# A change to a kernel

A Trainium2 kernel in raw Bass. Each change is traced through the code before it is run; then its result is given, and at the end why.

## The inputs

From the reference program:

~~~python
kernel_name = 'mk_gnn_resnorm_d4_gnn_r8_07f14a'
~~~

The reference program's inputs, by name, type and shape:

~~~text
x: float32 [12500, 64]
src: int32 [200000]
dst: int32 [200000]
edge_weight: float32 [200000]
edge_weight1: float32 [200000, 1]
L0_gnn_W1: float32 [64, 128]
L0_gnn_b1: float32 [128]
L0_gnn_W2: float32 [128, 64]
L0_gnn_b2: float32 [64]
L0_gnn_W3: float32 [64, 128]
L0_gnn_b3: float32 [128]
L0_gnn_W4: float32 [128, 64]
L0_gnn_b4: float32 [64]
L1_gnn_W1: float32 [128, 128]
L1_gnn_b1: float32 [128]
L1_gnn_Wt: float32 [1, 128]
L1_gnn_bt: float32 [128]
L1_gnn_W2: float32 [128, 128]
L1_gnn_b2: float32 [128]
L2_gnn_W1: float32 [64, 64]
L2_gnn_b1: float32 [64]
L2_gnn_W2: float32 [64, 64]
L2_gnn_b2: float32 [64]
L2_gnn_Wl: float32 [64, 64]
L2_gnn_bl: float32 [64]
L3_gnn_W1: float32 [3, 64, 64]
L3_gnn_b1: float32 [3, 64]
L3_gnn_gamma: float32 [3, 64]
L3_gnn_beta: float32 [3, 64]
L3_gnn_W2: float32 [3, 64, 64]
L3_gnn_b2: float32 [3, 64]
~~~

## The kernel

This version passes the check below. Parts that the changes do not touch are left out, as marked.

~~~python
from contextlib import ExitStack
import concourse.bass as bass
from concourse import mybir
ALU = mybir.AluOpType
ACT = mybir.ActivationFunctionType
AX = mybir.AxisListType
F32 = mybir.dt.float32
BF16 = mybir.dt.bfloat16
I32 = mybir.dt.int32
U32 = mybir.dt.uint32
P = 128
N = 12500
E = 200000
F = 64
H = 128
J = -(-N // P)
NPAD = J * P
U = 14
S = 4
# ... lines 20 to 23 left out
C = 7
NC = J // C
# ... lines 26 to 29 left out
CTURNS = NC // 2
CW = C * P // 2
KIND = ["wide", "narrow", "wide_skip", "residual", "conv", "conv_out", "gin", "gin", "gin"]
# ... lines 33 to 44 left out
class Tally:
    def __init__(self, sem):
        self.sem, self.base, self.n = sem, 0, 0
    def up(self, ins, by=1):
        ins.then_inc(self.sem, by)
        self.n += by
        return ins
    def value(self):
        return self.base + self.n
    def enter(self, i, per_turn):
        self.start, self.per_turn = self.base + self.n, per_turn
        self.base, self.n = self.start + i * per_turn, 0
    def leave(self, turns):
        assert self.n == self.per_turn, (self.n, self.per_turn)
        self.base, self.n = self.start + turns * self.per_turn, 0
def gnn_program(nc, x_nodes, src_cols, dst_cols, weight_cols, time_cols, src_row, first_row, before, weights, out):
    with ExitStack() as ctx:
# ... lines 62 to 65 left out
        def sem(name):
            return ctx.enter_context(nc.semaphore(name))
# ... lines 68 to 84 left out
        ps_main = psum("ps_main", [P, 4, 512])
        ps_out = psum("ps_out", [P, 2, 512])
        ps_last = psum("ps_last", [P, 2, 512])
        x_cur = sb("x_cur", [P, J * F])
        own = sb("own", [P, J * F])
        big = sb("big", [P, NPAD])
# ... lines 91 to 100 left out
        node_idx = sb("node_idx", [P, J + 2 * C], U32)
        node_pos = sb("node_pos", [P, J], U32)
        nidx = sb("nidx", [P, 2, C], U32)
        agg = sb("agg", [P, 2, C * F])
        z = sb("z", [P, 2, C * F])
        tmp = sb("tmp", [P, C * F])
        zT = sb("zT", [F, C * P])
        hT = sb("hT", [P, C * P])
# ... lines 109 to 118 left out
        dinv = sb("dinv", [P, J])
# ... lines 120 to 124 left out
        ident = sb("ident", [P, P])
# ... lines 126 to 132 left out
        earlier = sb("earlier", [P, 2, U1])
# ... lines 134 to 138 left out
        dst_lo, dst_hi, src_lo, src_hi = (big[:, q * T // 2:(q + 1) * T // 2].bitcast(BF16) for q in range(4))
        dst_i = big[:, 2 * T:3 * T].bitcast(I32)
        src_i = big[:, 3 * T:4 * T].bitcast(I32)
        col_f = big[:, 4 * T:5 * T]
        col_i = col_f.bitcast(I32)
        HOT = U * P
        hot_lo = big[:, 5 * T:5 * T + HOT].bitcast(BF16).rearrange("p (h u c) -> p h u c", h=2, u=U)
        hot_hi = big[:, 5 * T + HOT:5 * T + HOT + U * J].bitcast(BF16).rearrange("p (h u c) -> p h u c", h=2, u=U)
# ... lines 147 to 149 left out
        rows_t = big[:, 0:2 * W1G].rearrange("p (h c) -> p h c", h=2)
        hid = big[:, 2 * W1G:4 * W1G].rearrange("p (h c) -> p h c", h=2)
        merged = big[:, 4 * W1G:4 * W1G + 2 * W1G].rearrange("p (h c) -> p h c", h=2)
        src_b = big[:, 4 * W1G + 2 * W1G:4 * W1G + 4 * W1G].bitcast(I32).rearrange("p (h c) -> p h c", h=2)
        t_emb = big[:, 4 * W1G + 4 * W1G:4 * W1G + 5 * W1G]
        arg = big[:, 4 * W1G + 5 * W1G:4 * W1G + 6 * W1G]
        sums1 = own[:, 0:2 * W1G].rearrange("p (h c) -> p h c", h=2)
        same = own[:, 2 * W1G:2 * W1G + 2 * W1G].rearrange("p (h u c) -> p h u c", h=2, u=U1)
        scratch = own[:, 2 * W1G + 2 * W1G:2 * W1G + 3 * W1G]
        parts_s = big[:, 0:U1 * C * H].rearrange("p (k c) -> p k c", k=U1)
        parts_all = big[:, 0:U1 * C * H]
        part_sums = rows_flat[:, 0:U1 // 2 * C * H]
        agg1 = big[:, U1 * C * H:(U1 + 2) * C * H].rearrange("p (h c) -> p h c", h=2)
        dT = big[:, (U1 + 2) * C * H:(U1 + 3) * C * H]
        new_s = big[:, 2 * W1G:2 * W1G + 2 * C * H].rearrange("p (h c) -> p h c", h=2)
        new_t = big[:, 2 * W1G + 2 * C * H:2 * W1G + 4 * C * H].rearrange("p (h c) -> p h c", h=2)
        edges = own.rearrange("p (t q) -> p t q", q=4)
        digit = big[:, 0:T]
        time_i = big[:, 5 * T:6 * T]
        digit_hot, digit_sum, digit_tmp, digit_base = (big[:, 6 * T + q * P:6 * T + (q + 1) * P] for q in range(4))
        digit_col, digit_rank = sb("digit_col", [P, 1]), sb("digit_rank", [P, 1])
        move_idx, moving = idx[:, 0, 0:1], agg[:, 0, 0:4]
        out_of_order = sb("out_of_order", [P, 2])
        sort_flag = sb("sort_flag", [1, 1], I32)
        W = {}
        for name, (ap, shape, kind) in weights.items():
            W[name] = (sb("w_" + name, shape), ap, kind)
# ... lines 177 to 189 left out
        own_ready = sem("own_ready")
# ... lines 191 to 197 left out
        carry_in = sem("carry_in")
        carry_added = sem("carry_added")
        nidx_ready = sem("nidx_ready")
        agg_in = [sem("agg_in0"), sem("agg_in1")]
        z_ready = sem("z_ready")
        z_turned = sem("z_turned")
        zT_ready = sem("zT_ready")
        h_done = sem("h_done")
        hT_ready = sem("hT_ready")
        bn_var, bn_root, bn_ready = sem("bn_var"), sem("bn_root"), sem("bn_ready")
        o_taken = sem("o_taken")
        v_go, pe_go, act_go = sem("v_go"), sem("pe_go"), sem("act_go")
        o_done = sem("o_done")
        skip_ready = sem("skip_ready")
        ln_var, ln_root = sem("ln_var"), sem("ln_root")
        result_ready = sem("result_ready")
        result_out = sem("result_out")
        order_summed, flag_ready, copies_in = sem("order_summed"), sem("flag_ready"), sem("copies_in")
        s_step = Tally(sem("s_step"))
        cols_in, edges_in, unpacked, lines_out, again_in = sem("cols_in"), sem("edges_in"), sem("unpacked"), sem("lines_out"), sem("again_in")
        digit_ready, digit_used, digit_counted, digit_zeroed = sem("digit_ready"), sem("digit_used"), sem("digit_counted"), sem("digit_zeroed")
        rank_ready, edge_moved, edge_free = sem("rank_ready"), sem("edge_moved"), sem("edge_free")
        zeroed, fill_zeroed = sem("zeroed"), sem("fill_zeroed")
        x_ready, x_turned, xT_ready = sem("x_ready"), sem("x_turned"), sem("xT_ready")
        st_done, new_s_ready, new_t_ready = sem("st_done"), sem("new_s_ready"), sem("new_t_ready")
# ... lines 223 to 235 left out
        nidx1_ready, parts_in, parts_free = sem("nidx1_ready"), sem("parts_in"), sem("parts_free")
        agg1_in = [sem("agg1_in0"), sem("agg1_in1")]
        sd_turned, sd_ready, o1_done, o1_taken = sem("sd_turned"), sem("sd_ready"), sem("o1_done"), sem("o1_taken")
        parts_summed = sem("parts_summed")
        tmp_sum = sem("tmp_sum")
        block = ctx.enter_context(nc.Block())
        MATS = {0: (W["W1"][0], W["b1"][0], W["W2"][0]), 2: (W["W3"][0], W["b3"][0], W["W4"][0])}
        MATS[4] = (W["cW1"][0], W["cb1"][0], ident[0:F, 0:F])
        MATS[5] = (W["cW2"][0], W["cb2"][0], W["cWl"][0])
# ... lines 245 to 250 stand in the diff
        for name, (t, ap, kind) in W.items():
            LOADS.append((t[:], ap.partition_broadcast(P) if kind == "row" else ap))
        def if_unsorted(eng):
            eng.wait_ge(flag_ready, 1)
            return eng.If(eng.value_load(sort_flag[0:1, 0:1], min_val=0, max_val=1) > 0)
        @block.sync
        def _(sp):
            for dst, source in LOADS:
                sp.dma_start(dst, source).then_inc(inputs_in, 16)
# ... lines 260 to 282 left out
            def store_table(k):
                with sp.Fori(0, NC) as c:
                    sp.wait_ge(own_ready, c + NC * k + 1)
                    sp.dma_start(table_v[:, bass.ds(c * (C * F), C * F)], own[:, bass.ds(c * (C * F), C * F)]).then_inc(table_out, 16)
            def layer1():
                for h in range(2):
                    sp.sem_inc(s_out[h], 16)
                with sp.Fori(0, CTURNS) as i:
                    for h in range(2):
                        c = i * 2 + h
                        at = bass.ds(c * (C * H), C * H)
# ... lines 294 to 297 left out
                for h in range(2):
                    sp.wait_ge(s_out[h], 16 * CTURNS + 16)
                    sp.wait_ge(t_saved[h], 16 * CTURNS)
                    sp.wait_ge(t_out[h], 16 * C * CTURNS)
# ... lines 302 to 304 left out
                def load_group(m, h):
                    at = bass.ds(m * U1, U1)
# ... lines 307 to 309 left out
                    sp.dma_start(src_b[:, h, :], in_order["src_row"].rearrange("t p -> (t p)")[bass.ds(m * (U1 * P), U1 * P)]
                                 .partition_broadcast(P)).then_inc(edge_in[h], 16)
                    sp.dma_start(rows_t[:, h], fill_v[:, bass.ds(m * W1G, W1G)]).then_inc(edge_in[h], 16)
                def store_group(m, h):
                    sp.wait_ge(summed1, m + 1)
                    sp.dma_start(partial1_v[:, bass.ds(m * W1G, W1G)], sums1[:, h]).then_inc(stored1[h], 16)
# ... lines 316 to 331 left out
            with sp.Fori(0, NC) as c:
                for a in by_src_v:
                    sp.dma_start(a[:, bass.ds(c * (C * H), C * H)], zeros[:, 0:C * H]).then_inc(zeroed, 16)
            for k in range(PHASES):
# ... lines 336 to 338 left out
                with sp.Fori(0, TURNS) as i:
                    for s in range(S):
                        n = (i + TURNS * k) * S + s
                        sp.wait_ge(summed, n + S + 1)
                        sp.dma_start(partial_v[:, bass.ds((i * S + s) * (U * F), U * F)], rows[:, s]).then_inc(stored[s], 16)
# ... lines 344 to 346 left out
            with sp.Fori(0, NC) as c:
                at = bass.ds(c * (C * F), C * F)
                sp.wait_ge(result_ready, c + 1)
                sp.dma_start(out[:, at], x_cur[:, at]).then_inc(result_out, 16)
            sp.wait_ge(result_out, 16 * NC)
# ... lines 352 to 354 left out
            sp.wait_ge(zeroed, 16 * NC * U1)
            sp.wait_ge(fill_zeroed, 16 * G * len(ZERO_PHASES))
            sp.wait_ge(table_out, 16 * NC * PHASES)
# ... lines 358 to 360 left out
        def _(pool):
# ... lines 362 to 374 left out
            def gather_edges(k):
                pool.wait_ge(table_out, 16 * NC * (k + 1))
# ... lines 377 to 398 left out
            def gather_nodes(k):
                with pool.Fori(0, CTURNS) as i:
                    for h in range(2):
                        pool.wait_ge(nidx_ready, (i + (CTURNS + 1) * k) * 2 + h + 1)
                        pool.sem_inc(pool_go, 1)
                        for c in range(C):
# ... lines 405 to 407 left out
                            ).then_inc(agg_in[h], 16)
            def layer1():
# ... lines 410 to 440 left out
                pool.wait_ge(zeroed, 16 * NC * U1)
# ... lines 442 to 450 left out
                for h in range(2):
                    pool.wait_ge(s_out[h], 16 * CTURNS + 16)
                    pool.wait_ge(t_saved[h], 16 * CTURNS)
                    pool.wait_ge(t_out[h], 16 * C * CTURNS)
# ... lines 455 to 479 left out
                with pool.Fori(0, CTURNS) as i:
                    for h in range(2):
                        pool.wait_ge(nidx1_ready, i * 2 + h + 1)
                        pool.sem_inc(pool_go, 1)
                        for c in range(C):
                            pool.indirect_dma_start(
                                out=agg1[:, h, c * H:(c + 1) * H], out_offset=None, in_=partial1,
                                in_offset=bass.IndirectOffsetOnAxis(ap=nidx[:, h, c:c + 1], axis=0),
# ... lines 488 to 495 left out
        def _(pe):
            pe.wait_ge(order_summed, 1)
            pe.matmul(ps_last[0:1, 0, 0:1], out_of_order[:, 0:1], ones[:, 0:1], start=True, stop=True).then_inc(order_summed, 1)
            with if_unsorted(pe):
                for d in range(2):
                    pe.wait_ge(digit_zeroed, d + 1)
                    pe.matmul(ps_main[:, 0, 0:P], ones, digit_sum, start=True, stop=False, skip_group_check=True)
                    pe.sem_inc(digit_used, 1)
                    with pe.Fori(0, T) as t:
                        pe.wait_ge(digit_ready, t + (2 * T * d + 1))
                        pe.sem_inc(pe_go, 1)
                        pe.matmul(ps_main[:, 0, 0:P], ones, digit_hot, start=False, stop=False,
                                  skip_group_check=True).then_inc(digit_used, 1)
                    pe.matmul(ps_main[:, 0, 0:P], ones, digit_sum, start=False, stop=True,
                              skip_group_check=True).then_inc(digit_counted, 1)
                    with pe.Fori(0, T) as t:
                        pe.wait_ge(digit_ready, t + (2 * T * d + T + 1))
                        pe.sem_inc(pe_go, 1)
                        pe.matmul(ps_main[:, 1, 0:P], tri, digit_hot, start=True, stop=True)
                        pe.matmul(ps_main[:, 2, 0:P], ones, digit_hot, start=True, stop=True).then_inc(digit_counted, 1)
# ... lines 516 to 524 left out
            dst_counts, src_counts = ps_out[:, 0, 0:J], ps_out[:, 1, 0:J]
# ... lines 526 to 528 left out
            with pe.Fori(0, G // 2) as i:
                for h in range(2):
                    pe.wait_ge(hot_ready, i * 2 + h + 1)
                    pe.sem_inc(pe_go, 1)
# ... lines 533 to 537 left out
            def count_sources():
                clear(src_counts)
                pe.sem_inc(count_used, 2)
                with pe.Fori(0, G // 2) as i:
                    for h in range(2):
                        pe.wait_ge(count_ready, i * 2 + h + 1)
                        pe.sem_inc(pe_go, 1)
                        count(src_counts, h).then_inc(count_used, 1)
                close(src_counts).then_inc(src_counted, 1)
            def chain_carries(k):
                pe.wait_ge(summed, G * (k + 1) + S)
                pe.matmul(ps_last[:, 0, 0:F], chain, rows[:, S - 1, (U - 1) * F:U * F], start=True, stop=True).then_inc(carry_turned, 1)
            def transform_nodes(k):
# ... lines 551 to 585 stand in the diff
                            c = i * 2 + h
                            pe.wait_ge(hT_ready, c + (NC * (TURNED.index(k) + 1) + HT_EXTRA[k] + 1))
                            pe.wait_ge(o_taken, c + (NC * (k - 6) + 1))
                            pe.sem_inc(pe_go, 1)
                            for t in range(C):
                                ins = pe.matmul(ps_out[:, h, t * F:(t + 1) * F], bent[h][:, t * P:(t + 1) * P], second,
                                                start=True, stop=True)
                            ins.then_inc(o_done, 1)
            def layer1():
                for_s, for_t = W["eW1"][0][:, 0], W["eW1"][0][:, 1]
                def project(m, h, wait_free):
                    pe.wait_ge(x_ready, m + 1)
                    pe.sem_inc(pe_go, 1)
                    for c in range(C):
                        ins = pe.transpose(ps_out[0:F, c // 4, (c % 4) * P:(c % 4 + 1) * P],
                                           z[:, h, c * F:(c + 1) * F], ident[:])
                    ins.then_inc(x_turned, 1)
                    pe.wait_ge(xT_ready, m + 1)
                    if wait_free:
                        pe.wait_ge(new_s_ready, m)
                        pe.wait_ge(new_t_ready, m)
                    pe.sem_inc(pe_go, 1)
                    for c in range(C):
                        at = slice((c % 4) * P, (c % 4 + 1) * P)
                        pe.matmul(ps_main[:, c // 4, at], zT[:, c * P:(c + 1) * P], for_s, start=True, stop=True)
                        ins = pe.matmul(ps_main[:, 2 + c // 4, at], zT[:, c * P:(c + 1) * P], for_t, start=True, stop=True)
                    ins.then_inc(st_done, 1)
                project(0, 0, False)
                project(1, 1, True)
                with pe.Fori(1, CTURNS) as i:
                    for h in range(2):
                        project(i * 2 + h, h, True)
                pe.wait_ge(new_s_ready, NC)
                pe.wait_ge(new_t_ready, NC)
                pe.sem_inc(group1_done, 2)
                def merge_hidden(m, h):
                    pe.wait_ge(hid_ready, m + 1)
                    pe.wait_ge(same_ready, m + 1)
                    pe.sem_inc(pe_go, 1)
                    for u in range(U1):
                        ins = pe.matmul(ps_main[:, 2 * h + u // 4, (u % 4) * H:(u % 4 + 1) * H], same[:, h, u],
# ... lines 627 to 630 left out
                with pe.Fori(1, TURNS1) as i:
# ... lines 632 to 638 left out
                with pe.Fori(0, CTURNS) as i:
                    for h in range(2):
# ... lines 641 to 643 left out
                        pe.sem_inc(pe_go, 1)
                        for c in range(C):
                            at = slice((c % 4) * P, (c % 4 + 1) * P)
                            for half in range(2):
                                part = part_sums[:, (half * C + c) * H:(half * C + c + 1) * H]
                                pe.matmul(ps_main[:, c // 4, at], part, ident[:], start=half == 0, stop=half == 1)
                            ins = pe.transpose(ps_main[:, 2 + c // 4, at], agg1[:, h, c * H:(c + 1) * H], ident[:])
# ... lines 651 to 653 left out
                        pe.sem_inc(pe_go, 1)
                        for c in range(C):
                            at = slice(c * F, (c + 1) * F)
                            pe.matmul(ps_out[:, 0, at], hT[:, c * P:(c + 1) * P], W["eW2"][0][:, 0:F], start=True, stop=False)
                            ins = pe.matmul(ps_out[:, 0, at], dT[:, c * P:(c + 1) * P], W["eW2"][0][:, F:2 * F],
                                            start=False, stop=True)
                        ins.then_inc(o1_done, 1)
            for k in range(PHASES):
# ... lines 662 to 664 left out
                if k in MATS:
# ... lines 666 to 669 left out
        def _(act):
            with if_unsorted(act):
                act.sem_inc(act_go, 1)
            act.wait_ge(root_ready, 1)
            nc.scalar.activation(dinv[:], small[:, 0], ACT.Sqrt).then_inc(root_in, 1)
            def take_carries(k):
                act.wait_ge(carry_turned, k + 1)
                nc.scalar.copy(carry_rows[:, 0:F], ps_last[:, 0, 0:F]).then_inc(carry_in, 1)
            def bend_nodes(k):
                first, bias, _ = MATS[k]
# ... lines 680 to 703 stand in the diff
                    act.wait_ge(bn_ready, k - 5)
                    with act.Fori(0, CTURNS) as i:
                        for h in range(2):
                            c = i * 2 + h
                            act.wait_ge(o_done, c + (NC * TURNED.index(k) - 1))
                            act.sem_inc(act_go, 1)
                            nc.scalar.activation(bent[h], big[0:F, bass.ds(c * (C * P), C * P)], ACT.Relu,
                                                 bias=bn[:, 5:6], scale=bn[:, 4:5]).then_inc(hT_ready, 1)
            def root(n):
                act.wait_ge(ln_var, n)
                nc.scalar.activation(small[:, 3], small[:, 2], ACT.Sqrt).then_inc(ln_root, 1)
            def layer1():
                def turn_features(m):
                    act.wait_ge(x_turned, m + 1)
                    act.sem_inc(act_go, 1)
                    nc.scalar.copy(zT[:, 0:512], ps_out[0:F, 0])
                    nc.scalar.copy(zT[:, 512:C * P], ps_out[0:F, 1, 0:C * P - 512]).then_inc(xT_ready, 1)
                def take_targets(m, h):
                    act.wait_ge(st_done, m + 1)
                    act.wait_ge(t_free, m + 1)
                    act.sem_inc(act_go, 1)
                    nc.scalar.copy(new_t[:, h, 0:512], ps_main[:, 2])
                    nc.scalar.copy(new_t[:, h, 512:C * H], ps_main[:, 3, 0:C * H - 512]).then_inc(new_t_ready, 1)
                with act.Fori(0, CTURNS) as i:
# ... lines 728 to 730 left out
                def bend_hidden(m, h):
                    act.wait_ge(time_ready, m + 1)
                    act.sem_inc(act_go, 1)
# ... lines 734 to 736 left out
                    act.sem_inc(act_go, 1)
                    nc.scalar.activation(hid[:, h], arg, ACT.Silu).then_inc(hid_ready, 1)
                def take_merged(m, h):
                    act.wait_ge(group1_done, m + 3)
                    act.wait_ge(added_free, m + 1)
                    act.sem_inc(act_go, 1)
                    nc.scalar.copy(merged[:, h, 0:512], ps_main[:, 2 * h])
                    nc.scalar.copy(merged[:, h, 512:1024], ps_main[:, 2 * h + 1]).then_inc(merged_out, 1)
                last = G1 - 1
                bend_hidden(0, 0)
                with act.Fori(0, TURNS1 - 1) as i:
# ... lines 748 to 754 left out
                nc.scalar.copy(carry_rows, ps_last[:, 0, 0:H]).then_inc(carry1_in, 1)
                act.wait_ge(added, 16 * U1 * G1)
                act.sem_inc(parts_free, 1)
                with act.Fori(0, NC) as c:
                    act.wait_ge(sd_turned, c + 2)
                    for b, (start, end) in enumerate(((0, 512), (512, C * P))):
                        nc.scalar.copy(hT[:, start:end], ps_main[:, b, 0:end - start])
                        ins = nc.scalar.copy(dT[:, start:end], ps_main[:, 2 + b, 0:end - start])
                    ins.then_inc(sd_ready, 1)
            for k in range(PHASES):
                take_carries(k)
                if k in MATS:
# ... lines 767 to 773 left out
        def _(v):
            tt, ts = nc.vector.tensor_tensor, nc.vector.tensor_scalar
            step = v_step
            def settle():
                v.wait_ge(step.sem, step.value())
            def per_node(t, j0, n=C):
                return t[:, bass.ds(j0, n)].unsqueeze(2).to_broadcast([P, n, F])
            def split(t):
                return t.rearrange("p (j f) -> p j f", f=F)
            def sort_edges():
# ... lines 784 to 786 left out
                def tile_hot(t):
                    v.wait_ge(digit_used, s_used[0])
                    v.sem_inc(v_go, 1)
# ... lines 790 to 794 left out
                for d in range(2):
# ... lines 796 to 812 left out
                    with v.Fori(0, T) as t:
# ... lines 814 to 817 left out
                        v.sem_inc(v_go, 1)
# ... lines 819 to 822 left out
                        v.sem_inc(v_go, 1)
# ... lines 824 to 826 left out
                        v.sem_inc(v_go, 1)
# ... lines 828 to 869 left out
            with v.Fori(0, G // 2) as i:
                for h in range(2):
                    v.wait_ge(hot_used, i * 2 + h + 1)
                    v.sem_inc(v_go, 1)
                    hot(hot_lo[:, h], dst_lo, bass.ds((i * 2 + h) * U, U), U, P)
                    hot(hot_hi[:, h], dst_hi, bass.ds((i * 2 + h) * U, U), U, J).then_inc(hot_ready, 1)
# ... lines 876 to 916 left out
            step.up(tt(small[:, 4], small[:, 5], small[:, 1], ALU.mult))
            step.up(tt(node_pos, small[:, 6], small[:, 2], ALU.add))
            settle()
            step.up(ts(node_idx[:, 0:J], small[:, 4], float(ZERO_ROW), None, ALU.add))
            v.wait_ge(root_in, 1)
            settle()
            step.up(nc.vector.reciprocal(small[:, 7], dinv[:]))
            settle()
            step.up(nc.vector.tensor_copy(dinv[:], small[:, 7]))
            settle()
            def make_table(kind, chunk, c):
                if kind == "scaled":
                    tt(split(own[:, chunk]), split(x_cur[:, chunk]), per_node(dinv, c * C), ALU.mult).then_inc(own_ready, 1)
                else:
                    nc.vector.tensor_copy(own[:, chunk], x_cur[:, chunk]).then_inc(own_ready, 1)
            CENTER_STEPS = 5
            def center(c):
                def on():
                    settle()
                    v.sem_inc(v_go, 1)
                at, nodes = bass.ds(c * (C * F), C * F), bass.ds(c * C, C)
                on()
                step.up(nc.vector.tensor_reduce(small[:, 0][:, nodes], split(x_cur[:, at]), AX.X, ALU.add))
                on()
                step.up(ts(small[:, 1][:, nodes], small[:, 0][:, nodes], 1.0 / F, None, ALU.mult))
                on()
                step.up(tt(split(own[:, at]), split(x_cur[:, at]), per_node(small[:, 1], c * C), ALU.subtract))
                on()
                step.up(tt(tmp[:], own[:, at], own[:, at], ALU.mult))
                on()
                step.up(nc.vector.tensor_reduce(small[:, 0][:, nodes], split(tmp[:]), AX.X, ALU.add))
            def add_runs(k, weighted):
# ... lines 949 to 952 left out
                with v.Fori(0, TURNS) as i:
                    step.enter(i, S * (U + 1 + weighted))
                    for s in range(S):
                        n = (i + TURNS * k) * S + s
                        v.wait_ge(rows_in[s], (i + TURNS * k) * (16 * U) + 16 * U)
                        v.sem_inc(v_go, 1)
                        if weighted:
                            fresh = rows[:, s].rearrange("p (u f) -> p u f", f=F)
                            weight = edge_w[:, bass.ds((i * S + s) * U, U)].unsqueeze(2).to_broadcast([P, U, F])
                            step.up(tt(fresh, fresh, weight, ALU.mult))
                        for u in range(U):
                            before = rows[:, s, (u - 1) * F:u * F] if u else rows[:, (s - 1) % S, (U - 1) * F:U * F]
                            settle()
                            v.sem_inc(v_go, 1)
                            step.up(nc.vector.scalar_tensor_tensor(
                                rows[:, s, u * F:(u + 1) * F], before, mask_g[:, s, u:u + 1],
                                rows[:, s, u * F:(u + 1) * F], ALU.mult, ALU.add))
                        settle()
                        v.sem_inc(summed, 1)
                        ahead = bass.ds((i * S + (s + S)) * U, U)
                        nc.vector.tensor_copy(idx[:, s], src_idx_pad[:, ahead]).then_inc(idx_ready, 1)
                        step.up(nc.vector.tensor_copy(mask_g[:, s], mask_pad[:, ahead]))
                        if k == 0:
                            v.wait_ge(count_used, n + 1)
                            v.sem_inc(v_go, 1)
                            hot(hot_lo[:, s % 2], src_lo, bass.ds(n * U, U), U, P)
                            hot(hot_hi[:, s % 2], src_hi, bass.ds(n * U, U), U, J).then_inc(count_ready, 1)
                    step.leave(TURNS)
                settle()
            def finish_nodes(k):
                kind = KIND[k]
# ... lines 984 to 1051 stand in the diff
                for s in range(BN_PARTS):
                    ins = nc.vector.bn_stats(stats[:, s * 6:(s + 1) * 6], big[0:F, s * BN_LEN:(s + 1) * BN_LEN])
                step.up(ins)
                settle()
                step.up(nc.vector.bn_aggr(bn[:, 0:2], stats[:]))
                settle()
                ts(bn[:, 2:3], bn[:, 1:2], BN_EPS, None, ALU.add).then_inc(bn_var, 1)
                v.wait_ge(bn_root, l + 1)
                step.up(nc.vector.reciprocal(bn[:, 6:7], bn[:, 3:4]))
                settle()
                step.up(tt(bn[:, 4:5], bn[:, 6:7], W["gg"][0][:, l:l + 1], ALU.mult))
                settle()
                step.up(tt(bn[:, 7:8], bn[:, 0:1], bn[:, 4:5], ALU.mult))
                settle()
                tt(bn[:, 5:6], W["gbe"][0][:, l:l + 1], bn[:, 7:8], ALU.subtract).then_inc(bn_ready, 1)
                last = k == PHASES - 1
                with v.Fori(0, CTURNS) as i:
                    step.enter(i, 2 * (1 + CENTER_STEPS) if last else 0)
                    for h in range(2):
                        c = i * 2 + h
                        chunk = bass.ds(c * (C * F), C * F)
                        if last:
                            settle()
                        else:
                            v.wait_ge(own_ready, c + (NC * (k + 1) - 1))
                        v.wait_ge(o_done, c + (NC * TURNED.index(k) + 1))
                        v.sem_inc(v_go, 1)
                        tt(split(z[:, h]), split(ps_out[:, h, 0:C * F]), W["gb2"][0][:, l * F:(l + 1) * F].unsqueeze(1)
                           .to_broadcast([P, C, F]), ALU.add).then_inc(o_taken, 1)
                        v.wait_ge(o_taken, c + (NC * l + 3))
                        v.sem_inc(v_go, 1)
                        if last:
                            step.up(nc.vector.scalar_tensor_tensor(x_cur[:, chunk], z[:, h], 0.0, x_cur[:, chunk],
                                                                   ALU.max, ALU.add))
                            center(c)
                        else:
                            ts(own[:, chunk], z[:, h], 0.0, None, ALU.max).then_inc(own_ready, 1)
                    step.leave(CTURNS)
            def norm_layer(table, last=False):
                settle()
                ts(small[:, 2], small[:, 0], 1.0 / F, LN_EPS, ALU.mult, ALU.add).then_inc(ln_var, 1)
# ... lines 1093 to 1096 left out
                with v.Fori(0, NC) as c:
                    step.enter(c, 0 if last else 1)
                    chunk = bass.ds(c * (C * F), C * F)
                    ins = tt(split(x_cur[:, chunk]), split(own[:, chunk]), per_node(small[:, 4], c * C), ALU.mult)
# ... lines 1101 to 1104 left out
                    if table is not None:
                        settle()
                        v.sem_inc(v_go, 1)
                        make_table(table, chunk, c)
                    step.leave(NC)
                settle()
            norm_layer.n = 0
            def layer1():
                def spread(t, n=C):
                    return t.unsqueeze(1).to_broadcast([P, n, t.shape[1]])
                def settled():
                    settle()
                    v.sem_inc(v_go, 1)
                for h in range(2):
                    nc.vector.tensor_copy(z[:, h], x_cur[:, h * (C * F):(h + 1) * (C * F)]).then_inc(x_ready, 1)
                def take_sources(c, h, turn, more):
                    v.wait_ge(t_free, c + 1)
                    v.sem_inc(v_go, 1)
                    nc.vector.tensor_copy(nidx[:, h], node_pos[:, bass.ds(c * C, C)]).then_inc(pos_ready, 1)
                    v.wait_ge(st_done, c + 1)
                    v.wait_ge(s_out[h], turn * 16 + 16)
                    v.sem_inc(v_go, 1)
# ... lines 1127 to 1131 left out
                    if more:
                        nc.vector.tensor_copy(z[:, h], x_cur[:, bass.ds(c * (C * F) + 2 * C * F, C * F)]).then_inc(x_ready, 1)
# ... lines 1134 to 1138 left out
                def place_group(m, h):
                    nc.vector.tensor_copy(idx1[:, h], src_idx_pad[:, bass.ds(m * U1, U1)]).then_inc(idx1_ready, 1)
# ... lines 1141 to 1143 left out
                for h in range(2):
                    v.wait_ge(s_out[h], 16 * CTURNS + 16)
                    v.wait_ge(t_out[h], 16 * C * CTURNS)
                    v.wait_ge(t_saved[h], 16 * CTURNS)
# ... lines 1148 to 1152 left out
                with v.Fori(0, TURNS1) as i:
                    step.enter(i, 2 * (4 + 2 * U1))
                    for h in range(2):
# ... lines 1156 to 1164 left out
                        v.sem_inc(v_go, 1)
# ... lines 1166 to 1170 left out
                        v.sem_inc(v_go, 1)
# ... lines 1172 to 1182 left out
                        v.sem_inc(v_go, 1)
# ... lines 1184 to 1186 left out
                        v.sem_inc(v_go, 1)
# ... lines 1188 to 1190 left out
                        v.sem_inc(v_go, 1)
                        place_group(m + 2, h)
                        v.wait_ge(added_free, m + 1)
                        v.sem_inc(v_go, 1)
                        nc.vector.scalar_tensor_tensor(add_idx[:, h], earlier[:, h], float(2 * NPAD),
                                                       src_idx[:, bass.ds(m * U1, U1)], ALU.mult, ALU.add).then_inc(add_idx_ready, 1)
                        v.wait_ge(hid_ready, m + 1)
                        v.wait_ge(stored1[h], i * 16 + 16)
                        v.sem_inc(v_go, 1)
# ... lines 1200 to 1204 left out
                for h in range(2):
                    nc.vector.tensor_copy(nidx[:, h], node_idx[:, h * C:(h + 1) * C]).then_inc(nidx1_ready, 1)
                with v.Fori(0, CTURNS) as i:
                    step.enter(i, 2 * (4 + CENTER_STEPS))
                    for h in range(2):
                        c = i * 2 + h
                        chunk = bass.ds(c * (C * F), C * F)
                        v.wait_ge(parts_in, c * (16 * U1) + 16 * U1)
                        v.wait_ge(sd_turned, c + 1)
                        v.sem_inc(v_go, 1)
# ... lines 1215 to 1224 left out
                        tt(tmp[:], tmp[:], z[:, h], ALU.add).then_inc(tmp_sum, 1)
                        v.wait_ge(sd_turned, c + 2)
                        v.sem_inc(v_go, 1)
                        nc.vector.tensor_copy(nidx[:, h], node_idx[:, bass.ds(c * C + 2 * C, C)]).then_inc(nidx1_ready, 1)
                        v.wait_ge(tmp_sum, c + 1)
                        v.wait_ge(o1_done, c + 1)
                        v.sem_inc(v_go, 1)
                        tt(z[:, h], tmp[:], ps_out[:, 0, 0:C * F], ALU.add).then_inc(o1_taken, 1)
                        v.wait_ge(o1_taken, c + 2)
                        v.sem_inc(v_go, 1)
# ... lines 1235 to 1310 left out
~~~

## The check

Each version is built for the chip and then run in the instruction-level simulator with its race detector on. The run must end, and the outputs must be finite and agree with the reference within bounds. A version can fail by a data race, a semaphore race, a deadlock, NaN or inf, wrong values, a read of memory that it has not written, or a refusal by the build. The simulator fills memory that was never written with NaN and refuses most reads of bytes that still belong to an earlier tile. The race detector takes semaphore waits and drains, with what follows from them, as order. Queue order serves between TensorE's matmuls and transposes, except in the row-tile case below; on another engine it does not order a compute instruction's write after an earlier compute instruction's read, whatever the distance. It also counts as data races, when nothing orders them, two engines on one PSUM bank and 32-partition quadrant, reads included; two matmuls from different row tiles of one tiling mode into one bank and quadrant; and two Pool instructions in which different Q7 cores both read or both write the same 16 partitions, the cores being counted from each operand's start partition. A wait on an engine's compute instruction covers its earlier compute instructions. Most reads of SBUF or PSUM bytes last written under another tensor's name are refused, padding included.

## Change 1, to the kernel above

~~~diff
--- before.py
+++ after.py
@@ -245,6 +245,7 @@
         for l in range(PHASES - 6):
             MATS[6 + l] = (W["gW1"][0][:, l], W["gb1"][0][:, l:l + 1], W["gW2"][0][:, l])
         TURNED = sorted(MATS)
+        AHEAD = {"wide": 2, "wide_skip": 1, "conv": 2, "conv_out": 2}
         HT_EXTRA = {k: NC * max(0, k - 6) for k in TURNED}
         LOADS = [(x_cur[:], x_nodes), (dst_i, dst_cols), (src_i, src_cols), (edge_w, weight_cols), (before_c, before),
                  (first_b, first_row.partition_broadcast(P))]
@@ -551,35 +552,52 @@
                 first, _, second = MATS[k]
                 wide = first.shape[1]
                 gin = KIND[k] == "gin"
-                with pe.Fori(0, CTURNS) as i:
-                    for h in range(2):
-                        m = (i + CTURNS * TURNED.index(k)) * 2 + h + 1
-                        pe.wait_ge(z_ready, m)
-                        pe.sem_inc(pe_go, 1)
-                        for c in range(C):
-                            ins = pe.transpose(ps_main[0:F, c // 4, (c % 4) * P:(c % 4 + 1) * P],
-                                               z[:, h, c * F:(c + 1) * F], ident[:])
-                        ins.then_inc(z_turned, 1)
-                        pe.wait_ge(zT_ready, m)
-                        pe.sem_inc(pe_go, 1)
-                        for b in range(2):
-                            ins = pe.matmul(ps_main[0:wide, 2 + b, 0:CW], first, zT[:, b * CW:(b + 1) * CW],
-                                            start=True, stop=True)
-                        ins.then_inc(h_done, 1)
-                        if gin:
-                            pe.wait_ge(hT_ready, m + HT_EXTRA[k])
+                done = NC * TURNED.index(k)
+                def turn(c, h):
+                    pe.wait_ge(z_ready, c + (done + 1))
+                    pe.sem_inc(pe_go, 1)
+                    for b in range(C):
+                        ins = pe.transpose(ps_main[0:F, b // 4, (b % 4) * P:(b % 4 + 1) * P],
+                                           z[:, h, b * F:(b + 1) * F], ident[:])
+                    ins.then_inc(z_turned, 1)
+                def widen(c):
+                    pe.wait_ge(zT_ready, c + (done + 1))
+                    pe.sem_inc(pe_go, 1)
+                    for b in range(2):
+                        ins = pe.matmul(ps_main[0:wide, 2 + b, 0:CW], first, zT[:, b * CW:(b + 1) * CW],
+                                        start=True, stop=True)
+                    ins.then_inc(h_done, 1)
+                def project(c, h):
+                    if KIND[k] == "wide_skip":
+                        pe.wait_ge(skip_ready, c + 1)
+                    else:
+                        pe.wait_ge(hT_ready, c + (done + HT_EXTRA[k] + 1))
+                    pe.sem_inc(pe_go, 1)
+                    for b in range(C):
+                        ins = pe.matmul(ps_out[:, h, b * F:(b + 1) * F], hT[0:wide, b * P:(b + 1) * P], second,
+                                        start=True, stop=True)
+                    ins.then_inc(o_done, 1)
+                if gin:
+                    with pe.Fori(0, CTURNS) as i:
+                        for h in range(2):
+                            c = i * 2 + h
+                            turn(c, h)
+                            widen(c)
+                            pe.wait_ge(hT_ready, c + (done + HT_EXTRA[k] + 1))
                             pe.sem_inc(pe_go, 1)
-                            continue
-                        if KIND[k] == "wide_skip":
-                            pe.wait_ge(skip_ready, i * 2 + h + 1)
-                            pe.sem_inc(pe_go, 1)
-                        else:
-                            pe.wait_ge(hT_ready, m + HT_EXTRA[k])
-                            pe.sem_inc(pe_go, 1)
-                        for c in range(C):
-                            ins = pe.matmul(ps_out[:, 0, c * F:(c + 1) * F], hT[0:wide, c * P:(c + 1) * P], second,
-                                            start=True, stop=True)
-                        ins.then_inc(o_done, 1)
+                else:
+                    turn(0, 0)
+                    with pe.Fori(0, CTURNS - 1) as i:
+                        for h in range(2):
+                            c = i * 2 + h
+                            widen(c)
+                            turn(c + 1, 1 - h)
+                            project(c, h)
+                    widen(NC - 2)
+                    turn(NC - 1, 1)
+                    project(NC - 2, 0)
+                    widen(NC - 1)
+                    project(NC - 1, 1)
                 if gin:
                     with pe.Fori(0, CTURNS) as i:
                         for h in range(2):
@@ -680,24 +698,34 @@
                 wide = first.shape[1]
                 kind = KIND[k]
                 bend = ACT.Identity if kind in ("conv_out", "gin") else ACT.Relu
-                with act.Fori(0, CTURNS) as i:
-                    for h in range(2):
-                        m = (i + CTURNS * TURNED.index(k)) * 2 + h + 1
-                        act.wait_ge(z_turned, m)
-                        act.sem_inc(act_go, 1)
-                        nc.scalar.copy(zT[:, 0:512], ps_main[0:F, 0])
-                        nc.scalar.copy(zT[:, 512:C * P], ps_main[0:F, 1, 0:C * P - 512]).then_inc(zT_ready, 1)
-                        act.wait_ge(h_done, m)
-                        act.sem_inc(act_go, 1)
-                        if kind in ("gin", "wide"):
-                            for b in range(2):
-                                ins = nc.scalar.activation(big[0:wide, bass.ds((i * 2 + h) * (C * P) + b * CW, CW)],
-                                                           ps_main[0:wide, 2 + b, 0:CW], bend, bias=bias)
-                        if kind != "gin":
-                            for b in range(2):
-                                ins = nc.scalar.activation(hT[0:wide, b * CW:(b + 1) * CW],
-                                                           ps_main[0:wide, 2 + b, 0:CW], bend, bias=bias)
-                        ins.then_inc(hT_ready, 1)
+                done = NC * TURNED.index(k)
+                def take_turned(c):
+                    act.wait_ge(z_turned, c + (done + 1))
+                    act.sem_inc(act_go, 1)
+                    nc.scalar.copy(zT[:, 0:512], ps_main[0:F, 0])
+                    nc.scalar.copy(zT[:, 512:C * P], ps_main[0:F, 1, 0:C * P - 512]).then_inc(zT_ready, 1)
+                def bend_block(c):
+                    act.wait_ge(h_done, c + (done + 1))
+                    act.sem_inc(act_go, 1)
+                    if kind != "gin":
+                        for b in range(2):
+                            ins = nc.scalar.activation(hT[0:wide, b * CW:(b + 1) * CW],
+                                                       ps_main[0:wide, 2 + b, 0:CW], bend, bias=bias)
+                    if kind in ("gin", "wide"):
+                        for b in range(2):
+                            ins = nc.scalar.activation(big[0:wide, bass.ds(c * (C * P) + b * CW, CW)],
+                                                       ps_main[0:wide, 2 + b, 0:CW], bend, bias=bias)
+                    ins.then_inc(hT_ready, 1)
+                if kind == "gin":
+                    with act.Fori(0, NC) as c:
+                        take_turned(c)
+                        bend_block(c)
+                else:
+                    take_turned(0)
+                    with act.Fori(0, NC - 1) as c:
+                        bend_block(c)
+                        take_turned(c + 1)
+                    bend_block(NC - 1)
                 if kind == "gin":
                     act.wait_ge(bn_var, k - 5)
                     nc.scalar.activation(bn[:, 3:4], bn[:, 2:3], ACT.Sqrt).then_inc(bn_root, 1)
@@ -984,68 +1012,95 @@
                 per = {"wide": 1, "wide_skip": 1, "narrow": 3, "residual": 5 + CENTER_STEPS, "conv": 1, "conv_out": 3 + CENTER_STEPS, "gin": 0}[kind]
                 for h in range(2):
                     nc.vector.tensor_copy(nidx[:, h], node_idx[:, h * C:(h + 1) * C]).then_inc(nidx_ready, 1)
-                with v.Fori(0, CTURNS) as i:
-                    step.enter(i, 2 * per)
-                    for h in range(2):
-                        c = i * 2 + h
-                        chunk = bass.ds(c * (C * F), C * F)
+                done = NC * TURNED.index(k) if k in MATS else 0
+                def take_sums(c, h, turn, free=False, first=False):
+                    chunk = bass.ds(c * (C * F), C * F)
+                    v.wait_ge(agg_in[h], (turn + CTURNS * k) * (16 * C) + 16 * C)
+                    v.sem_inc(v_go, 1)
+                    if not free:
+                        v.wait_ge(z_turned, c + (done - 1))
+                        v.sem_inc(v_go, 1)
+                    if kind == "gin":
+                        tt(z[:, h], agg[:, h], own[:, chunk], ALU.add).then_inc(z_ready, 1)
+                    else:
+                        if kind in AHEAD:
+                            settle()
+                            if not first:
+                                v.wait_ge(z_ready, c + done)
+                            v.sem_inc(v_go, 1)
+                        step.up(tt(tmp[:], agg[:, h], own[:, chunk], ALU.add))
+                        settle()
+                        v.sem_inc(v_go, 1)
+                        ins = tt(split(z[:, h]), split(tmp[:]), per_node(dinv, c * C), ALU.mult)
+                        if k in MATS:
+                            ins.then_inc(z_ready, 1)
+                        else:
+                            step.up(ins)
+                    nc.vector.tensor_copy(nidx[:, h], node_idx[:, bass.ds(c * C + 2 * C, C)]).then_inc(nidx_ready, 1)
+                def finish(c, h, last_taken=None):
+                    chunk = bass.ds(c * (C * F), C * F)
+                    if kind in ("narrow", "residual"):
+                        bias = (W["b2"] if kind == "narrow" else W["b4"])[0][:]
+                        settle()
+                        v.sem_inc(v_go, 1)
+                        step.up(tt(split(tmp[:]), split(z[:, h]), bias.unsqueeze(1).to_broadcast([P, C, F]), ALU.add))
+                        settle()
+                        v.sem_inc(v_go, 1)
                         if kind == "narrow":
-                            v.wait_ge(own_ready, c + NC * (k + 1))
-                        elif kind in ("residual", "conv_out"):
-                            settle()
-                        v.wait_ge(agg_in[h], (i + CTURNS * k) * (16 * C) + 16 * C)
-                        v.sem_inc(v_go, 1)
-                        if kind == "gin":
-                            v.wait_ge(z_turned, c + (NC * TURNED.index(k) - 1))
-                            v.sem_inc(v_go, 1)
-                            tt(z[:, h], agg[:, h], own[:, chunk], ALU.add).then_inc(z_ready, 1)
+                            nc.vector.scalar_tensor_tensor(split(own[:, chunk]), split(tmp[:]), 0.0,
+                                                           per_node(dinv, c * C), ALU.max, ALU.mult).then_inc(own_ready, 1)
                         else:
-                            step.up(tt(tmp[:], agg[:, h], own[:, chunk], ALU.add))
+                            step.up(nc.vector.scalar_tensor_tensor(z[:, h], tmp[:], 0.0, x_cur[:, chunk],
+                                                                   ALU.max, ALU.add))
                             settle()
                             v.sem_inc(v_go, 1)
-                            ins = tt(split(z[:, h]), split(tmp[:]), per_node(dinv, c * C), ALU.mult)
-                            if k in MATS:
-                                ins.then_inc(z_ready, 1)
-                            else:
-                                step.up(ins)
-                        nc.vector.tensor_copy(nidx[:, h], node_idx[:, bass.ds(c * C + 2 * C, C)]).then_inc(nidx_ready, 1)
-                        if kind in ("narrow", "residual"):
-                            bias = (W["b2"] if kind == "narrow" else W["b4"])[0][:]
-                            settle()
-                            v.sem_inc(v_go, 1)
-                            step.up(tt(split(tmp[:]), split(z[:, h]), bias.unsqueeze(1).to_broadcast([P, C, F]), ALU.add))
-                            settle()
-                            v.sem_inc(v_go, 1)
+                            step.up(tt(x_cur[:, chunk], z[:, h], x_cur[:, chunk], ALU.add))
+                            center(c)
+                        return
+                    if kind == "wide_skip":
+                        v.wait_ge(hT_ready, c + (done + HT_EXTRA[k] + 1))
+                        v.sem_inc(v_go, 1)
+                        tt(hT[:], hT[:], big[:, bass.ds(c * (C * P), C * P)], ALU.add).then_inc(skip_ready, 1)
+                    v.wait_ge(o_done, c + (done + 1))
+                    v.sem_inc(v_go, 1)
+                    product = ps_out[:, h, 0:C * F]
+                    if kind == "conv_out":
+                        v.wait_ge(z_ready, last_taken + (done + 1))
+                        v.sem_inc(v_go, 1)
+                        step.up(tt(split(tmp[:]), split(product), W["cbl"][0][:].unsqueeze(1).to_broadcast([P, C, F]), ALU.add))
+                        settle()
+                        v.sem_inc(v_go, 1)
+                        step.up(tt(x_cur[:, chunk], tmp[:], x_cur[:, chunk], ALU.add))
+                        center(c)
+                    else:
+                        tt(split(own[:, chunk]), split(product), per_node(dinv, c * C), ALU.mult).then_inc(own_ready, 1)
+                if kind in AHEAD:
+                    ahead = AHEAD[kind]
+                    for c in range(ahead):
+                        take_sums(c, c, 0, free=True, first=c == 0)
+                    with v.Fori(0, CTURNS - 1) as i:
+                        step.enter(i, 2 * per)
+                        for h in range(2):
+                            take_sums(i * 2 + (h + ahead), (h + ahead) % 2, i + (h + ahead) // 2, free=ahead == 1)
+                            finish(i * 2 + h, h, i * 2 + (h + ahead))
+                        step.leave(CTURNS - 1)
+                    if ahead == 1:
+                        take_sums(NC - 1, 1, CTURNS - 1, free=True)
+                    finish(NC - 2, 0, NC - 1)
+                    finish(NC - 1, 1, NC - 1)
+                else:
+                    with v.Fori(0, CTURNS) as i:
+                        step.enter(i, 2 * per)
+                        for h in range(2):
+                            c = i * 2 + h
                             if kind == "narrow":
-                                nc.vector.scalar_tensor_tensor(split(own[:, chunk]), split(tmp[:]), 0.0,
-                                                               per_node(dinv, c * C), ALU.max, ALU.mult).then_inc(own_ready, 1)
-                            else:
-                                step.up(nc.vector.scalar_tensor_tensor(z[:, h], tmp[:], 0.0, x_cur[:, chunk],
-                                                                       ALU.max, ALU.add))
+                                v.wait_ge(own_ready, c + NC * (k + 1))
+                            elif kind == "residual":
                                 settle()
-                                v.sem_inc(v_go, 1)
-                                step.up(tt(x_cur[:, chunk], z[:, h], x_cur[:, chunk], ALU.add))
-                                center(c)
-                            continue
-                        m = (i + CTURNS * TURNED.index(k)) * 2 + h + 1
-                        if kind == "gin":
-                            continue
-                        if kind == "wide_skip":
-                            v.wait_ge(hT_ready, m + HT_EXTRA[k])
-                            v.sem_inc(v_go, 1)
-                            tt(hT[:], hT[:], big[:, bass.ds(c * (C * P), C * P)], ALU.add).then_inc(skip_ready, 1)
-                        v.wait_ge(o_done, m)
-                        v.sem_inc(v_go, 1)
-                        product = ps_out[:, 0, 0:C * F]
-                        if kind == "conv_out":
-                            step.up(tt(split(tmp[:]), split(product), W["cbl"][0][:].unsqueeze(1).to_broadcast([P, C, F]), ALU.add))
-                            settle()
-                            v.sem_inc(v_go, 1)
-                            step.up(tt(x_cur[:, chunk], tmp[:], x_cur[:, chunk], ALU.add))
-                            center(c)
-                        else:
-                            tt(split(own[:, chunk]), split(product), per_node(dinv, c * C), ALU.mult).then_inc(own_ready, 1)
-                    step.leave(CTURNS)
+                            take_sums(c, h, i, free=kind != "gin")
+                            if kind != "gin":
+                                finish(c, h)
+                        step.leave(CTURNS)
             def norm_hidden(k):
                 l = k - 6
                 v.wait_ge(hT_ready, NC * (TURNED.index(k) + 1) + HT_EXTRA[k])
~~~

### Trace

1. Hunks in order.
- Hunk 1 adds `AHEAD` = {wide 2, wide_skip 1, conv 2, conv_out 2}.
- Hunk 2 (TensorE) splits the node loop into `turn`, `widen` and `project`. It pipelines them for kinds other than gin. Touched: `z`, `zT`, `hT`, `ps_main` banks 0 to 3, and `ps_out[:, h]` where `ps_out[:, 0]` stood. Semaphores: `z_ready`, `z_turned`, `zT_ready`, `h_done`, `hT_ready`, `skip_ready`, `o_done`.
- Hunk 3 (ScalarE) adds `take_turned` and `bend_block`, with the `hT` write now before the `big` write.
- Hunk 4 (VectorE) adds `take_sums` and `finish`, the lookahead, and new waits on `z_turned` and `z_ready`. Touched: `tmp`, `z`, `agg`, `nidx`, `own`, `x_cur`, `hT`, `big`, `ps_out`.

2. Constants. J = 98, C = 7, NC = 14, CTURNS = 7. `TURNED` = [0, 2, 4, 5, 6, 7, 8], so `done` is 0, 14, 28, 42 for k = 0, 2, 4, 5. A product is 7·64 = 448 fp32, inside one 512-fp32 bank. `ps_out[:, 0]` and `ps_out[:, 1]` are separate banks.

3. Coverage of blocks. On TensorE, `turn(0)`, then the loop with c = 0..11 doing widen(c), turn(c+1), project(c), then widen(12), turn(13), project(12), widen(13), project(13). Each block appears once. On VectorE with ahead 2: takes 0 and 1, loop takes 2..13 with finishes 0..11, then finishes 12 and 13. With ahead 1: take 0, loop takes 1..12, then take 13. The slots `(h + ahead) % 2` equal c mod 2, and turn `i + (h + ahead) // 2` equals c // 2. For c = 12, turn 6 at k = 0 waits 6·112+112 = 784, the whole of seven gathers.

4. Step tally. wide, wide_skip and conv: one `step.up` in the take and none in the finish, `per` = 1. conv_out: 1 + 2 + 5 = 8 = `3 + CENTER_STEPS`. narrow: 2 + 1 = 3. residual: 2 + 3 + 5 = 10. The assert in `leave` holds.

5. Can lookahead deadlock? At k = 0, take(2) waits `z_turned` ≥ 1, given by `turn(0)`, which needs `z_ready` 1 from take(0). finish(0) waits `o_done` 1; project(0) needs turn(1), fed by take(1). In the middle, project(c) needs take(c+1), always issued before finish(c), for ahead 1 as well. In the tail, project(12) needs turn(13) and take(13), both before finish(12). No cycle.

6. Is `z` overwritten early? For ahead 2, take(c) waits `z_turned` ≥ c+done-1, which means block c-2 is transposed. For ahead 1 there is no such wait, but take(c) follows finish(c-2), which waited for `o_done` of c-2, an increment after turn(c-2). Closed.

7. `ps_main` and `zT`. turn(c+1) writes banks 0 and 1 after widen(c) waited `zT_ready` c+1, so ScalarE's copies are over. widen(c+1) writes banks 2 and 3 after project(c) waited `hT_ready` (or `skip_ready`, which follows it), carried by the last activation in `bend_block`. take_turned(c+1) overwrites `zT` after bend_block(c) waited `h_done` of c. Closed.

8. `hT`. bend_block(c+1) waits `h_done` of widen(c+1), and widen(c+1) stands behind project(c) on TensorE. The check takes a wait on an engine's compute instruction as covering its earlier compute instructions. In wide_skip, Vector's add into `hT` is followed by `skip_ready` and project(c), so the next activation is behind it too.

9. `agg` and `nidx`. The `nidx` copy comes after `agg_in` is complete and after the reads of `agg`; its `nidx_ready` covers them before Pool gathers c+2. Closed.

10. `ps_out`: does project(c) overwrite bank h before finish(c-2) has read it? With ahead 2, TensorE has no wait in `project` on a Vector read. With ahead 2, the order must come from `z_ready` in turn(c+1). With ahead 2, Vector issues take(2), finish(0), take(3), finish(1). project(2) follows turn(3), which waits for take(3), and that covers finish(0). In a middle trip, project(7) follows turn(8); take(8) stands behind finish(5). project(12) follows turn(13); take(13) stands behind finish(10). All of these close.

11. The last block has no turn(14). Vector's tail is take(12), finish(10), take(13), finish(11), finish(12), finish(13). TensorE's tail is `project(NC - 2, 0)`, `widen(NC - 1)`, `project(NC - 1, 1)`. project(13) writes `ps_out[:, 1]`; finish(11) reads `ps_out[:, 1, 0:448]` through `product`. TensorE's latest Vector wait is `z_ready` = 14 at k = 0, incremented by take(13), before finish(11). widen(13) waits `zT_ready`, and project(13) waits `hT_ready` 14. Both come from ScalarE, whose tail waits only on `z_turned` and `h_done`, increments of TensorE. No chain reaches finish(11)'s read. finish(11)'s `own_ready` is not waited on by TensorE here. The matmul and the read share a bank and all quadrants; the Trainium skill's PSUM page asks for semaphore guarding by bank and quadrant. This is an unordered write after read, first met in phase 0, and again for conv and conv_out.

12. With ahead 1 (wide_skip): take(13) is followed by finish(12) and comes after finish(11). project(13) also waits `skip_ready`, from finish(13)'s add, behind finish(11). Sound there, so the fault belongs to ahead 2.

13. `tmp` between takes: `settle()` plus `v.wait_ge(z_ready, c + done)` orders the new sum after the previous `z` product. The first take of a phase settles on steps of `add_runs`, later than the old readers. In conv_out, `finish` waits for `z_ready` of the last take before writing `tmp`. In the loop, the take's `settle()` also covers the previous `center`. In the tail, finish(12) follows finish(11) directly: `center`'s last `tensor_reduce` reads `tmp`, and finish(12) writes `tmp` after only `o_done` and an already satisfied `z_ready`. No settle stands between, so this is a second race, in phase 5; finish(13) after finish(12) repeats it.

14. Ranking. The bank-1 conflict between project(13) and finish(11) lies in phase 0 and comes from absent order, whatever the timing. The `tmp` race comes later. No hang, build limit or miscount was found ahead of them. The forecast is a data race on `ps_out[:, 1]`.

Verdict before the run: it fails with a data race (chance of passing: 4 in 100).

### Result

The version failed with a data race.

~~~text
PsumBankConflict: PSUM bank conflict (core 0): PE WRITE(ps_out) and the earlier DVE READ(ps_out) both use PSUM bank 5, partitions 0-31, and nothing orders them: the earlier instruction is DVE instruction #2371 and engine PE is only synchronized with DVE instructions through #2369.
Prior Instruction I-6644 : DVE TensorTensor out=[dt.float32@own_set:R[DVE_tmp_6655][[6272, 128], [1, 448]]] in=[dt.float32@ps_out_set+512:[[1024, 128], [1, 448]], dt.float32@dinv_set:R[DVE_tmp_6649][[98, 128], [1, 7], [0, 64]]] op=AluOpType.mult  update:S[own_ready]++1
Current Instruction I-4344 :  PE Matmult out=[dt.float32@ps_out_set+512:[[1024, 128], [1, 64]]] in=[dt.float32@w_W2_set:[[64, 128], [1, 64]], dt.float32@hT_set:[[896, 128], [1, 128]]] start_tensor_calc=True stop_tensor_calc=True tile_size=(128, 128) tile_position=(0, 0) 
~~~

## Trying a fix

Step 11 found this fault. The PE write to `ps_out_set+512` with `w_W2_set` is project(13), and DVE #2371 is the product read in finish(11). PE reaches only #2369, likely take(13)'s `z` product, with #2370 its `nidx` copy. Step 13's `tmp` race is mended too.

~~~diff
--- before.py
+++ after.py
@@ -1066,4 +1066,5 @@
                     product = ps_out[:, h, 0:C * F]
                     if kind == "conv_out":
+                        settle()
                         v.wait_ge(z_ready, last_taken + (done + 1))
                         v.sem_inc(v_go, 1)
@@ -1079,12 +1080,15 @@
                     for c in range(ahead):
                         take_sums(c, c, 0, free=True, first=c == 0)
-                    with v.Fori(0, CTURNS - 1) as i:
+                    with v.Fori(0, CTURNS - ahead) as i:
                         step.enter(i, 2 * per)
                         for h in range(2):
                             take_sums(i * 2 + (h + ahead), (h + ahead) % 2, i + (h + ahead) // 2, free=ahead == 1)
                             finish(i * 2 + h, h, i * 2 + (h + ahead))
-                        step.leave(CTURNS - 1)
-                    if ahead == 1:
-                        take_sums(NC - 1, 1, CTURNS - 1, free=True)
+                        step.leave(CTURNS - ahead)
+                    if ahead == 2:
+                        take_sums(NC - 2, 0, CTURNS - 1)
+                        finish(NC - 4, 0, NC - 2)
+                        finish(NC - 3, 1, NC - 2)
+                    take_sums(NC - 1, 1, CTURNS - 1, free=ahead == 1)
                     finish(NC - 2, 0, NC - 1)
                     finish(NC - 1, 1, NC - 1)
~~~

With ahead 2 the tail becomes take(12), finish(10), finish(11), take(13), so `z_ready` 14 now covers the bank-1 read before project(13). finish(11) needs only project(11), behind turn(12) and take(12), so no cycle forms. The loop has five trips, or six with ahead 1, and `per` is unchanged. The added `settle()` orders `tmp` after `center`. The remaining risk is a race in left-out lines, such as readers of `src_counts` in bank 1. Chance of passing: 83 in 100.

The patched version passed the check.

The run confirms the new tail together with the `settle()` before the `tmp` write; neither hunk ran alone, and the patched version was not run on a chip. It cures the fault by program order and adds no semaphore. It gives up one overlap in wide, conv and conv_out: take(13) is issued after finish(11), so turn(13) waits for that too. The try calls the tie of #2369 to take(13)'s `z` product likely; the printed order of `z` product, `nidx` copy and product read fits #2369, #2370 and #2371.

## Why change 1 failed

The rule comes from the message and the stated check: two engines on one bank and quadrant need an order. In wide, wide_skip, conv and conv_out the older kernel used one bank for the products, but block c's `z_ready` came after Vector's read of block c-1, so each overwrite was ordered.

For `tmp` the stated check gives the rule: on Vector, queue order does not order a write after an earlier read.

The Trainium skill's PSUM page says overlapping accesses raise a hardware error without arbitration. Whether these overlap on a chip was not run; two ScalarE round trips stand between take(13)'s `z_ready` and project(13), but they do not order the read.

The trace in hindsight. The forecast was right, and for the real cause. Step 11 decided it, and step 12 correctly confined the fault to lookahead 2. Recounted: 6·112 + 112 = 784, and the conv_out steps are 1 + 2 + 5 = 8. The result settles the bank 1 conflict in phase 0; the same gap for conv and conv_out was not run. Step 13's second fault, `tmp` rewritten after `center`'s last reduce, was not shown by a run either. The patched version has neither gap. No deciding step rested on left-out lines or a guess.

To carry over. When a pipelined loop protects a reused buffer only through the next block's input semaphore, trace the drained tail separately: the last write has no next input to carry the reader's order.
